# Hand-over from the attention phase to the recurrent scan, and the order of vector work at the end of each sweep

A Trainium2 kernel in raw Bass, reviewed for correctness before it was run.

## The reference

~~~python
import numpy as np
import jax
import jax.numpy as jnp
def _softmax(x, axis=-1):
    return jax.nn.softmax(x, axis=axis)
def _gelu(x):
    return jax.nn.gelu(x, approximate=True)
def _silu(x):
    return jax.nn.silu(x)
def _sigmoid(x):
    return jax.nn.sigmoid(x)
def _layernorm(x, axis=-1, eps=1e-05):
    m = jnp.mean(x, axis=axis, keepdims=True)
    v = jnp.var(x, axis=axis, keepdims=True)
    return (x - m) / jnp.sqrt(v + eps)
def _scatter_add(tgt, idx, src, axis=0):
    return tgt.at[idx].add(src)
def _segment_sum(src, seg, n):
    return jax.ops.segment_sum(src, seg, n)
kernel_name = 'mk_adaln_attn_ffn_d1_seqx_r2_e4ecda'
def setup_inputs(seed: int=0):
    np.random.seed(seed)
    _w = jnp.asarray
    def _rec_inputs():
        import jax
        import jax.numpy as jnp
        _rk = jax.random.key(seed)
        x = -0.000125 + 0.9999 * jax.random.normal(jax.random.fold_in(_rk, 1), (2, 2048, 512), jnp.float32)
        _lenS = 2048 - jax.random.randint(jax.random.fold_in(_rk, 7), (2,), 0, max(1, 2048 // 4) + 1, jnp.int32)
        _lenS2 = 2048 - jax.random.randint(jax.random.fold_in(_rk, 8), (2,), 0, max(1, 2048 // 4) + 1, jnp.int32)
        cond_1024 = 0.00513981 + 1.0024 * jax.random.normal(jax.random.fold_in(_rk, 11), (2, 512), jnp.float32)
        return (x, cond_1024)
    x, cond_1024 = _rec_inputs()
    def _L0_cond_setup():
        import jax, jax.numpy as jnp
        import numpy as np
        IN_FEATURES = 512
        OUT_FEATURES = 512
        BATCH = 32
        SEQ = 512
        EPS = 1e-08
        key = jax.random.key(seed)
        k1, k2, k3 = jax.random.split(key, 3)
        Efou = jax.random.normal(k1, (BATCH, SEQ, IN_FEATURES), dtype=jnp.float32)
        y = jax.random.normal(k2, (BATCH, IN_FEATURES), dtype=jnp.float32)
        weight = jax.random.normal(k3, (IN_FEATURES, OUT_FEATURES), dtype=jnp.float32)
        return {'Efou': Efou, 'y': y, 'weight': weight}
    _L0_cond_all = _L0_cond_setup()
    _L0_cond_in = {k: v for k, v in _L0_cond_all.items() if k in ('weight',)}
    del _L0_cond_all
    def _L0_attn_setup():
        import jax, jax.numpy as jnp
        import numpy as np
        D_MODEL = 512
        N_HEADS = 16
        D_HEAD = D_MODEL // N_HEADS
        WIN = 128
        NEG_INF = -1e+30
        def _band_mask(nb: int):
            ti = jnp.arange(WIN)[:, None]
            tj = jnp.arange(2 * WIN)[None, :]
            base = (tj >= ti + 1) & (tj <= ti + WIN)
            first = base & (tj >= WIN)
            rest = jnp.broadcast_to(base, (nb - 1, WIN, 2 * WIN))
            return jnp.concatenate([first[None], rest], axis=0)
        key = jax.random.key(seed)
        k1, k2, k3 = jax.random.split(key, 3)
        B, L = (4, 2048)
        x = jax.random.normal(k1, (B, L, D_MODEL), dtype=jnp.float32)
        w_qkv = jax.random.normal(k2, (D_MODEL, 3 * D_MODEL), dtype=jnp.float32) * (1.0 / np.sqrt(D_MODEL))
        w_out = jax.random.normal(k3, (D_MODEL, D_MODEL), dtype=jnp.float32) * (1.0 / np.sqrt(D_MODEL))
        return {'x': x, 'w_qkv': w_qkv, 'w_out': w_out}
    _L0_attn_all = _L0_attn_setup()
    _L0_attn_in = {k: v for k, v in _L0_attn_all.items() if k in ('w_qkv', 'w_out')}
    del _L0_attn_all
    def _L0_cond2_setup():
        import jax, jax.numpy as jnp
        import numpy as np
        N, T, D, H = (128, 256, 512, 512)
        key = jax.random.key(seed)
        k1, k2, k3, k4 = jax.random.split(key, 4)
        x = jax.random.normal(k1, (N, T, D), dtype=jnp.float32)
        h0 = jax.random.normal(k2, (N, H), dtype=jnp.float32)
        Wx = jax.random.normal(k3, (D, H), dtype=jnp.float32) / np.sqrt(D)
        Wh = jax.random.normal(k4, (H, H), dtype=jnp.float32) / np.sqrt(H)
        b = jnp.zeros((H,), dtype=jnp.float32)
        return {'x': x, 'h0': h0, 'Wx': Wx, 'Wh': Wh, 'b': b}
    _L0_cond2_all = _L0_cond2_setup()
    _L0_cond2_in = {k: v for k, v in _L0_cond2_all.items() if k in ('Wx', 'Wh', 'b')}
    del _L0_cond2_all
    def _L0_ffn_setup():
        import jax, jax.numpy as jnp
        import numpy as np
        HIDDEN = 512
        INTER = 2048
        key = jax.random.key(seed)
        k1, k2, k3, k4, k5 = jax.random.split(key, 5)
        hidden_states = jax.random.normal(k1, (4, 1024, HIDDEN), dtype=jnp.float32)
        W1 = jax.random.normal(k2, (HIDDEN, INTER), dtype=jnp.float32) * (1.0 / np.sqrt(HIDDEN))
        b1 = jax.random.normal(k3, (INTER,), dtype=jnp.float32) * 0.02
        W2 = jax.random.normal(k4, (INTER, HIDDEN), dtype=jnp.float32) * (1.0 / np.sqrt(INTER))
        b2 = jax.random.normal(k5, (HIDDEN,), dtype=jnp.float32) * 0.02
        return {'hidden_states': hidden_states, 'W1': W1, 'b1': b1, 'W2': W2, 'b2': b2}
    _L0_ffn_all = _L0_ffn_setup()
    _L0_ffn_in = {k: v for k, v in _L0_ffn_all.items() if k in ('W1', 'b1', 'W2', 'b2')}
    del _L0_ffn_all
    return {'x': x, 'cond_1024': cond_1024, 'L0_cond_weight': _L0_cond_in['weight'], 'L0_attn_w_qkv': _L0_attn_in['w_qkv'], 'L0_attn_w_out': _L0_attn_in['w_out'], 'L0_cond2_Wx': _L0_cond2_in['Wx'], 'L0_cond2_Wh': _L0_cond2_in['Wh'], 'L0_cond2_b': _L0_cond2_in['b'], 'L0_ffn_W1': _L0_ffn_in['W1'], 'L0_ffn_b1': _L0_ffn_in['b1'], 'L0_ffn_W2': _L0_ffn_in['W2'], 'L0_ffn_b2': _L0_ffn_in['b2']}
def reference(x, cond_1024, L0_cond_weight, L0_attn_w_qkv, L0_attn_w_out, L0_cond2_Wx, L0_cond2_Wh, L0_cond2_b, L0_ffn_W1, L0_ffn_b1, L0_ffn_W2, L0_ffn_b2):
    import jax
    import jax.numpy as jnp
    def _L0_cond_ref(Efou, y, weight):
        import jax, jax.numpy as jnp
        import numpy as np
        IN_FEATURES = 512
        OUT_FEATURES = 512
        BATCH = 32
        SEQ = 512
        EPS = 1e-08
        scale = 1.0 / np.sqrt(np.float32(weight.shape[0]))
        ys = y * scale
        d = jax.lax.rsqrt(jnp.einsum('bi,io->bo', ys * ys, weight * weight) + EPS)
        out = jnp.einsum('bsi,io->bso', Efou * ys[:, None, :], weight) * d[:, None, :]
        return out
    def _L0_attn_ref(x, w_qkv, w_out):
        import jax, jax.numpy as jnp
        import numpy as np
        D_MODEL = 512
        N_HEADS = 16
        D_HEAD = D_MODEL // N_HEADS
        WIN = 128
        NEG_INF = -1e+30
        def _band_mask(nb: int):
            ti = jnp.arange(WIN)[:, None]
            tj = jnp.arange(2 * WIN)[None, :]
            base = (tj >= ti + 1) & (tj <= ti + WIN)
            first = base & (tj >= WIN)
            rest = jnp.broadcast_to(base, (nb - 1, WIN, 2 * WIN))
            return jnp.concatenate([first[None], rest], axis=0)
        B, L, D = x.shape
        nb = L // WIN
        qkv = (x @ w_qkv).reshape(B, L, 3, N_HEADS, D_HEAD)
        q, k, v = (qkv[:, :, 0], qkv[:, :, 1], qkv[:, :, 2])
        def to_blocks(t):
            return t.transpose(0, 2, 1, 3).reshape(B, N_HEADS, nb, WIN, D_HEAD)
        qb, kb, vb = (to_blocks(q), to_blocks(k), to_blocks(v))
        zero_blk = jnp.zeros_like(kb[:, :, :1])
        k_kv = jnp.concatenate([jnp.concatenate([zero_blk, kb[:, :, :-1]], axis=2), kb], axis=3)
        v_kv = jnp.concatenate([jnp.concatenate([zero_blk, vb[:, :, :-1]], axis=2), vb], axis=3)
        scale = 1.0 / np.sqrt(D_HEAD)
        scores = jnp.einsum('bhnqd,bhnkd->bhnqk', qb, k_kv) * scale
        scores = jnp.where(_band_mask(nb), scores, NEG_INF)
        attn = jax.nn.softmax(scores, axis=-1)
        ob = jnp.einsum('bhnqk,bhnkd->bhnqd', attn, v_kv)
        out = ob.reshape(B, N_HEADS, L, D_HEAD).transpose(0, 2, 1, 3).reshape(B, L, D)
        return out @ w_out
    def _L0_cond2_ref(x, h0, Wx, Wh, b):
        import jax, jax.numpy as jnp
        import numpy as np
        N, T, D, H = (128, 256, 512, 512)
        xp = jnp.einsum('ntd,dh->nth', x, Wx) + b
        def step(prev_h, xp_t):
            next_h = jnp.tanh(xp_t + prev_h @ Wh)
            return (next_h, next_h)
        _, h = jax.lax.scan(step, h0, jnp.swapaxes(xp, 0, 1))
        return jnp.swapaxes(h, 0, 1)
    def _L0_ffn_ref(hidden_states, W1, b1, W2, b2):
        import jax, jax.numpy as jnp
        import numpy as np
        HIDDEN = 512
        INTER = 2048
        h = jax.nn.relu(jnp.einsum('bsh,hi->bsi', hidden_states, W1) + b1)
        return jnp.einsum('bsi,ih->bsh', h, W2) + b2
    x = x + _L0_attn_ref(_L0_cond_ref(x, cond_1024, L0_cond_weight), L0_attn_w_qkv, L0_attn_w_out)
    x = x + _L0_ffn_ref(_L0_cond2_ref(x, cond_1024, L0_cond2_Wx, L0_cond2_Wh, L0_cond2_b), L0_ffn_W1, L0_ffn_b1, L0_ffn_W2, L0_ffn_b2)
    return x
_drawn_inputs = setup_inputs
def setup_inputs(seed=0):
    import zlib
    import numpy as np
    out = dict(_drawn_inputs(seed))
    spreads = {'L0_cond2_b': (0.0, 0.1)}
    factors = {'L0_ffn_b1': 4.463, 'L0_ffn_b2': 3.248}
    for name, (base, spread) in spreads.items():
        noise = np.random.default_rng([zlib.crc32(name.encode()), seed]).standard_normal(out[name].shape)
        drawn = base * np.exp(spread * noise) if base else spread * noise
        out[name] = jnp.asarray(drawn.astype(out[name].dtype))
    for name, factor in factors.items():
        out[name] = (out[name] * factor).astype(out[name].dtype)
    return out
~~~

## The kernel before

This version passed the check below.

Parts that the change does not touch are left out, as marked.

~~~python
from contextlib import ExitStack
import concourse.bass as bass
from concourse import mybir
P = 128
F32 = mybir.dt.float32
F32R = mybir.dt.float32r
I32 = mybir.dt.int32
I8 = mybir.dt.int8
ALU = mybir.AluOpType
ACT = mybir.ActivationFunctionType
AX_X = mybir.AxisListType.X
NEG_INF = -1e30
EPS = 1e-8
STATE_TOLERANCE = 2.0 ** -17
KB = 1024
SPLIT = ("xT", "x1T", "cT", "q", "k", "oT")
SBUF_FROM, SBUF_TO = 16512, 229344
class Item:
    def __init__(self, name):
        self.name, self.use, self.split = name, None, None
        self.kind, self.w = name.rstrip("_")[:-1], int(name.rstrip("_")[-1])
class Plan:
    def __init__(self, slots, rounds, round_splits, use0, split0):
        self.slots, self.items = [[Item(name) for name in names] for names in slots], {}
        self.first_use, self.rounds, self.first_split, self.use0 = 2 * rounds, rounds, round_splits, use0
        self.last = False
        use, split = use0, split0
        for s, row in enumerate(self.slots):
            for item in row:
                self.items[item.name], item.slot = item, s
                if item.kind != "oT":
                    item.use, use = use, use + 1
                if item.kind in SPLIT:
                    item.split, split = split, split + 1
        self.uses, self.splits = use - use0, split - split0
def block_kernel(nc, x, cond, w_cond, w_qkv, w_out, w_x, w_h, b_h, w1, b1, w2, b2, out):
    B, L, D = x.shape
    DC = D // P
    HEAD = 32
    GH = P // HEAD
    WIN = P
    TT = 2 * WIN
    BLK = TT // WIN
    NT = B * L // TT
    TPB = NT // B
    RUN = 32
    COLS = B * L // RUN
    CPB = COLS // B
    CPT = TT // RUN
    MAX_SWEEPS = CPB + 1
    F = w1.shape[1]
    FC = F // P
    TS = 4
    NF = RUN // TS
    HR = 4
    assert COLS == P and D == 512 and WIN == P and TPB % 2 == 0
    SCALE = float(HEAD) ** -0.5
    COND_SCALE = float(D) ** -0.5
    UNITS = BLK * DC
    x_tiles = x.rearrange("b l d -> (b l) d").rearrange("(n q p) d -> n p q d", q=BLK, p=P)
    out_by_run = out.rearrange("b l d -> (b l) d").rearrange("(p t) d -> p t d", t=RUN)
    residual = nc.dram_tensor("residual", (B * L, D), F32, kind="Internal").ap()
    res_tiles = residual.rearrange("(n q p) d -> n p q d", q=BLK, p=P)
    res_by_run = residual.rearrange("(p t) d -> p t d", t=RUN)
    xp_dram = nc.dram_tensor("xp_dram", (NT, P, DC * TT), F32, kind="Internal").ap()
    h_dram = nc.dram_tensor("h_dram", (RUN, P, DC * COLS), F32, kind="Internal").ap()
    def put(name, shape, at, dt=F32):
        n = 4
        for d in shape[1:]:
            n *= d
        assert SBUF_FROM + at + n <= SBUF_TO, (name, at + n)
        return nc.alloc_sbuf_tensor_at(name, shape, dt, offset=SBUF_FROM + at), at + n
    def pair(name, shape, at):
        hi, at = put(name + "_hi", shape, at, F32R)
        lo, at = put(name + "_lo", shape, at, F32R)
        return (hi, lo), at
    R1, R2 = 0, 64 * KB
    w_cond_s, a = pair("w_cond", [P, DC, D], R1)
    w_qkv_s, a = pair("w_qkv", [P, DC, 3 * D], a)
    assert a == R2
    w_out_s, a = pair("w_out", [P, DC, D], R2)
    w_x_s, a = pair("w_x", [P, DC, D], a)
    x_nat = [None, None]
    x_nat[0], a = put("x_nat0", [P, BLK, D], a)
    x_nat[1], a = put("x_nat1", [P, BLK, D], a)
    x1_nat, a = put("x1_nat", [P, BLK, D], a)
    x1T_at = a
    x1T, a = pair("x1T", [P, DC, TT], a)
    cT_at = a
    cT, a = pair("cT", [P, DC, TT], a)
    kT, a = pair("kT", [P, DC, 4, P], a)
    v_nat, a = put("v_nat", [P, 4, D], a)
    qT, a = pair("qT", [P, DC, TT], a)
    xT, a = pair("xT", [P, DC, TT], a)
    own_at = a
    own_T, prev_T, probs = [], [], []
    for group, name, n in ((own_T, "own_T", 2), (prev_T, "prev_T", 2), (probs, "probs", 4)):
        if group is probs:
            probs_at = a
        for i in range(n):
            t, a = put(f"{name}{i}", [P, GH, P], a)
            group.append(t)
    oT, a = pair("oT", [P, DC, P], a)
    ident, a = put("ident", [P, P], a)
    own_mask, a = put("own_mask", [P, P], a)
    prev_mask, a = put("prev_mask", [P, P], a)
    xp_stage, a = put("xp_stage", [P, DC, TT], a)
    stage_v, a = put("stage_v", [P, DC, D], a)
    stage_own, stage_probs, stage_q = (put(name, [P, DC, D], at)[0] for name, at in (
        ("stage_own", own_at), ("stage_probs", probs_at), ("stage_q", x1T_at)))
    mix_end = a
    w_sq = (x1_nat, xp_stage)
    xp, _ = put("xp", [P, DC, COLS, RUN], R1)
    w1_hi_sb, a = put("w1_hi_sb", [P, DC, F], R2, F32R)
    states, a = put("states", [P, HR, DC, COLS], a)
    pre, a = put("pre", [P, 2, DC, COLS], a)
    starts, a = put("starts", [P, DC, COLS], a)
    drift, a = put("drift", [P, DC, COLS], a)
    w2_stage = [None] * FC
    for m in (FC - 2, FC - 1):
        w2_stage[m], a = put(f"w2_stage{m}", [P, D], a)
    assert a == cT_at
    w_h_sb, a = put("w_h_sb", [P, DC, D], a)
    w1_lo_sb, a = put("w1_lo_sb", [P, DC, F], a, F32R)
    w1_s = (w1_hi_sb, w1_lo_sb)
    w1_stage = [None, None]
    w1_stage[0], w1_stage_end = put("w1_stage0", [P, F], a)
    w1_stage[1], a = put("w1_stage1", [P, F], w1_stage_end)
    w2_stage_at = a
    for m in range(FC - 2):
        w2_stage[m], a = put(f"w2_stage{m}", [P, D], a)
    scan_end = a
    w2_s, a = pair("w2", [P, FC, D], R1)
    assert a == R2
    h_s, hid_s = [None, None], [None] * 4
    h_s[0], a = pair("h0", [P, TS, DC, COLS], R2 + 32 * KB)
    h_in_sb, a = put("h_in_sb", [P, TS, DC, COLS], w1_stage_end - 8 * KB)
    assert a == w1_stage_end
    a = cT_at
    for i in range(2):
        hid_s[i], a = pair(f"hid{i}", [P, TS * COLS], a)
    a = w1_stage_end
    for i in range(2, 4):
        hid_s[i], a = pair(f"hid{i}", [P, TS * COLS], a)
    assert a == w2_stage_at
    h_s[1], a = pair("h1", [P, TS, DC, COLS], a)
    res_in, a = put("res_in", [P, TS, D], a)
    y_out = [None, None]
    y_out[0], a = put("y_out0", [P, D], a)
    y_out[1], a = put("y_out1", [P, D], a)
    assert a <= scan_end
    a = scan_end
    hid_tmp = [None, None]
    hid_tmp[0], a = put("hid_tmp0", [P, TS * COLS], a)
    hid_tmp[1], a = put("hid_tmp1", [P, TS * COLS], a)
    b2_rows, a = put("b2_rows", [P, D], a)
    a = max(mix_end, a)
    own_pred, a = put("own_pred", [P, P], a, I8)
    small = {}
    for name, shape in (("ones", [P, 1]), ("cond_T", [P, DC, B]), ("bh_T", [P, DC]), ("b1_T", [P, FC]),
                        ("ys", [P, DC, B]), ("ys_sq", [P, DC, B]), ("demod", [P, DC, B]), ("ys_tile", [P, NT, DC]),
                        ("demod_tile", [P, NT, DC]), ("before_tile", [P, NT // 2]), ("ys_now", [P, DC]),
                        ("demod_now", [P, DC]), ("before_now", [P, 1]), ("neg_max", [P, 4, GH]),
                        ("row_max", [P, 4, GH]), ("row_sum", [P, 4, GH]), ("row_inv", [P, 4, GH]),
                        ("worst", [P, 1]), ("off", [P, 1])):
        small[name], a = put(name, shape, (a + 31) // 32 * 32)
    (ones, cond_T, bh_T, b1_T, ys, ys_sq, demod, ys_tile, demod_tile, before_tile, ys_now, demod_now, before_now,
     neg_max, row_max, row_sum, row_inv, worst, off) = small.values()
    sweep_on, a = put("sweep_on", [1, 1], (a + 31) // 32 * 32, I32)
    with ExitStack() as ctx:
        def sem(name):
            return ctx.enter_context(nc.semaphore(name))
        ps = ctx.enter_context(nc.psum_tensor("ps", [P, 8, 512], F32))
# ... lines 174 to 189 left out
        demod_set = sem("demod_set")
        work_full = sem("work_full")
        work_empty = [sem("work_empty0"), sem("work_empty1")]
        split_hi = sem("split_hi")
# ... lines 194 to 204 left out
        res_out = sem("res_out")
        xp_out = sem("xp_out")
        xp_in = sem("xp_in")
        w_h_in = sem("w_h_in")
# ... lines 209 to 238 left out
        SET_IDENT, SET_ALL = 10, 12
# ... lines 240 to 244 left out
        STAGED_AFTER = {4: 1, 5: 2}
        WEIGHTS = len(parts)
        LAG_T, LAG_V = 4, 5
        CREDIT = 4
        SLOTS = UNITS + LAG_V
        FL = 2
        H_AT = 12
        MID = [["v1_", "x1T0", "x1T1"], [], ["xp0", "xT0"], ["xp1", "xT1"], ["cT0"], ["cT1"], ["k0"], ["k1"],
               ["oT0", "q0"], [], ["q1"], ["out0"], ["oT1", "v0", "out1"]]
        FIRST = [["xT0", "xT1"], ["cT0"], ["cT1"], [], ["k0"], ["k1"], [], [],
                 ["oT0", "q0"], ["q1"], [], ["out0"], ["oT1", "v0", "out1"]]
        ENDING = [["v1_", "x1T0", "x1T1"], [], ["xp0"], [], [], ["xp1"], [], [],
                  ["oT0"], ["out0"], [], [], ["oT1", "out1"], ["x1T0_", "x1T1_"], ["xp0_", "xp1_"]]
        BEFORE = [["xT0", "xT1"], ["cT0", "cT1"], ["k0", "k1"], ["q0", "q1"], ["v0", "v1"]]
        HALF_AHEAD = ("q1",)
        BEFORE_EXP = ("v", "xT", "x1T", "xp")
        TURNS = ("xT", "x1T")
# ... lines 262 to 265 left out
        SPLIT0 = before.splits + first.splits - mid.splits
        assert mid.uses % 2 == 0 and len(MID) == len(FIRST) == SLOTS
        def plan_of(n, kind):
            if kind == "first":
# ... lines 270 to 273 left out
        def steps_before(n, half):
            return n * 2 * UNITS + half * (DC + 1)
        def emptied(eng, plan, name):
            use = plan.items[name].use
            eng.wait_ge(work_empty[use % 2], 1 + plan.rounds + use // 2 + 1)
        def last_emptied(eng, plan):
            use = plan.use0 - 1
            eng.wait_ge(work_empty[use % 2], 1 + plan.rounds + use // 2 + 1)
        def all_tiles(eng, tile):
            tile(0, 0, "first", 0)
            with eng.Fori(0, (NT - 2) // 2) as it:
                tile(it * 2 + 1, 1, "mid", it + 1)
                tile(it * 2 + 2, 0, "mid", it + 1)
            tile(NT - 1, 1, "last", NT // 2)
        def scores_of(par, u):
            all_s = score_bank[u % 2].rearrange("p b (h k) -> p (b h) k", h=2)
            first, second = all_s[:, :, 0:P], all_s[:, :, P:2 * P]
            return (all_s, second, first) if par == 0 and u < DC else (all_s, first, second)
        LAST = plan_of(NT - 1, "last")
        block = ctx.enter_context(nc.Block())
        @block.sync
        def _(sp):
            sp.sem_inc(res_out, 16)
            sp.sem_inc(xp_out, 16)
            for j in range(HR):
                sp.sem_inc(h_out[j], 16)
# ... lines 300 to 312 left out
            def store_xp(plan, name, n):
                emptied(sp, plan, name)
                sp.dma_start(xp_dram[bass.ds(n, 1)].rearrange("n p f -> (n p) f"),
                             xp_stage[:, :, :].rearrange("p c t -> p (c t)")).then_inc(xp_out, 16)
            def tile(n, par, kind, load):
                plan = plan_of(n, kind)
                if kind == "mid":
                    store_xp(plan, "xp1", n - 1)
                emptied(sp, plan, "out1")
                sp.dma_start(res_tiles[bass.ds(n, 1)].rearrange("n p q d -> (n p) q d"), x1_nat[:, :, :])\
                    .then_inc(res_out, 16)
# ... lines 324 to 326 left out
            tile(0, 0, "first", True)
            with sp.Fori(0, (NT - 4) // 2) as it:
                tile(it * 2 + 1, 1, "mid", True)
                tile(it * 2 + 2, 0, "mid", True)
            tile(NT - 3, 1, "mid", True)
            tile(NT - 2, 0, "mid", False)
            sp.wait_ge(work_full, LAST.first_use + LAST.items["v1_"].use + 1)
            def load_xp(n):
                sp.dma_start(xp[:, :, n * CPT:(n + 1) * CPT, :],
                             xp_dram[n].rearrange("p (c n t) -> p c n t", c=DC, t=RUN)).then_inc(xp_in, 16)
            sp.dma_start(w_h_sb[:, :, :], w_h.rearrange("(c p) n -> p c n", p=P)).then_inc(w_h_in, 16)
            sp.wait_ge(xp_out, 16 + 16 * (NT - 2))
            for n in range(NT - 2):
                load_xp(n)
            tile(NT - 1, 1, "last", False)
            sp.wait_ge(res_out, 16 + 16 * NT)
            def load_h(n, signal):
                sp.dma_start(h_in_sb[:, :, :, :].rearrange("p t c n -> p t (c n)"),
# ... lines 345 to 349 left out
            with sp.While(lambda: sp.snap(again)):
# ... lines 351 to 357 left out
                EARLY = 5
# ... lines 359 to 391 left out
        def _(gp):
# ... lines 393 to 415 left out
            all_tiles(gp, tile)
            emptied(gp, LAST, "xp1_")
            gp.wait_ge(res_out, 16 + 16 * NT)
            gp.wait_ge(xp_out, 16 + 16 * (NT - 2))
            gp.dma_start(b2_rows[:, :], b2.rearrange("(a n) -> a n", a=1).to_broadcast([P, D])).then_inc(b2_in, 16)
            for k in range(2):
# ... lines 422 to 443 left out
        def _(act):
# ... lines 445 to 455 left out
            def full(plan, item):
                act.wait_ge(work_full, plan.first_use + item.use + 1)
            def emit(plan, item, n, par):
                name, w = item.kind, item.w
# ... lines 460 to 465 left out
                full(plan, item)
                bank = work_bank[item.use % 2]
                if name == "xT":
                    for j in range(2):
# ... lines 470 to 487 left out
                elif name == "v":
                    nc.scalar.activation(v_nat[:, 2 * par + w, :], bank, ACT.Copy).then_inc(work_empty[item.use % 2], 1)
                elif name == "xp":
                    if w == 0 and not plan.last:
                        act.wait_ge(xp_out, 16 * n)
                    for j in range(2):
                        c = 2 * w + j
                        if plan.last:
                            k = NT - 1 if item.name[-1] == "_" else NT - 2
                            dst = xp[:, c, k * CPT:(k + 1) * CPT, :].rearrange("p n t -> p (n t)")
                        else:
                            dst = xp_stage[:, c, :]
                        last = nc.scalar.activation(dst, bank[:, j * TT:(j + 1) * TT], ACT.Identity,
                                                    bias=bh_T[:, c:c + 1])
                    last.then_inc(work_empty[item.use % 2], 1)
            act.wait_ge(now_set, 1)
            for i, row in enumerate(before.slots):
# ... lines 505 to 518 left out
            def tile(n, par, kind, half):
                plan = plan_of(n, kind)
                for s in range(len(plan.slots)):
                    row = plan.slots[s]
                    if kind != "last" and s == plan.items["xT0"].slot:
                        act.wait_ge(now_set, n + 2)
                    if row and row[0].name[:2] == "oT":
# ... lines 526 to 531 left out
                    if s < UNITS:
                        U = n * UNITS + s
# ... lines 534 to 549 left out
            with act.While(lambda: act.snap(again)):
                s = act.snap(sweep, min_val=0, max_val=MAX_SWEEPS)
                with act.Fori(0, RUN // HR) as tr:
                    for j in range(HR):
                        G = s * RUN + tr * HR + j
                        act.wait_ge(h_out[j], 16 + (s * (RUN // HR) + tr) * 16)
                        for m in range(DC):
                            act.wait_ge(add_done, G * DC + m + 1)
                            nc.scalar.activation(states[:, j, m, :], pre[:, j % 2, m, :], ACT.Tanh).then_inc(h_done, 1)
                act.wait_ge(flag_ready, s + 2)
                act.reg_add(sweep, sweep, 1)
# ... lines 561 to 589 left out
        def _(dve):
# ... lines 591 to 603 left out
            def lo_part(plan, item, n, par):
                name, w = item.kind, item.w
                if name == "out":
                    dve.wait_ge(work_full, plan.first_use + item.use + 1)
                    if w == 0:
                        dve.wait_ge(res_out, 16 + n * 16)
                    nc.vector.tensor_tensor(x1_nat[:, w, :], work_bank[item.use % 2], x_nat[par][:, w, :], ALU.add)\
                        .then_inc(work_empty[item.use % 2], 1)
                    return
                if item.split is None:
                    return
                dve.wait_ge(split_hi, plan.first_split + item.split + 1)
                if name == "oT":
                    nc.vector.tensor_tensor(oT[1][:, :, :], o_bank, oT[0][:, :, :].bitcast(F32), ALU.subtract)\
                        .then_inc(o_ready, 1)
                    return
                bank = work_bank[item.use % 2]
                if name == "x1T":
                    last = nc.vector.tensor_tensor(x1T[1][:, 2 * w:2 * w + 2, :], bank.rearrange("p (c t) -> p c t", c=2),
# ... lines 623 to 631 left out
                else:
                    dst, factor = (xT, ys_now) if name == "xT" else (cT, demod_now)
                    for j in range(2):
                        c = 2 * w + j
                        last = nc.vector.scalar_tensor_tensor(
                            out=dst[1][:, c, :], in0=bank[:, j * TT:(j + 1) * TT], scalar=factor[:, c:c + 1],
                            in1=dst[0][:, c, :].bitcast(F32), op0=ALU.mult, op1=ALU.subtract)
                last.then_inc(work_empty[item.use % 2], 1)
            dve.wait_ge(cond_in, 16 * B)
            then(nc.vector.tensor_scalar(ys[:, :, :], cond_T[:, :, :], COND_SCALE, None, ALU.mult))
# ... lines 642 to 675 left out
            def tile(n, par, kind, half):
# ... lines 677 to 682 left out
                if par == 0:
                    own(nc.vector.tensor_copy(before_now[:, :], before_tile[:, bass.ds(half, 1)]))
                def max_of(u):
                    dve.wait_ge(scores_done, n * UNITS + u + 1)
                    _, prev, own_s = scores_of(par, u)
                    if par == 0 and u < DC:
                        own(nc.vector.tensor_scalar(prev, prev, before_now[:, 0:1], None, ALU.add))
                    dve.sem_inc(select_gate, 1)
                    own(nc.vector.copy_predicated(prev, own_pred[:, :].unsqueeze(1).to_broadcast([P, GH, P]), own_s))
                    own(nc.vector.reduce_max(row_max[:, u % 4, :], prev, AX_X))
                    nc.vector.tensor_scalar(neg_max[:, u % 4, :], row_max[:, u % 4, :], -SCALE, None, ALU.mult)\
                        .then_inc(max_ready, 1)
                def invert(u):
                    dve.wait_ge(exp_done, CREDIT + n * UNITS + u + 1)
                    nc.vector.reciprocal(row_inv[:, u % 4, :], row_sum[:, u % 4, :]).then_inc(inv_ready, 1)
                def mask(u):
                    dve.wait_ge(turn_done, CREDIT + n * UNITS + u + 1)
                    dve.wait_ge(pv_done, CREDIT + n * UNITS + u - 1)
                    nc.vector.tensor_tensor(own_T[u % 2][:, :, :], turn_bank,
                                            own_mask[:, :].unsqueeze(1).to_broadcast([P, GH, P]), ALU.mult)
                    nc.vector.tensor_tensor(prev_T[u % 2][:, :, :], turn_bank,
                                            prev_mask[:, :].unsqueeze(1).to_broadcast([P, GH, P]), ALU.mult)\
                        .then_inc(masked, 1)
                for s in range(len(plan.slots)):
                    row = plan.slots[s]
                    if kind != "last" and s == plan.items["xT0"].slot:
                        nc.vector.tensor_copy(ys_now[:, :], ys_tile[:, bass.ds(n + 1, 1), :].rearrange("p b c -> p (b c)"))
                        nc.vector.tensor_copy(demod_now[:, :], demod_tile[:, bass.ds(n + 1, 1), :].rearrange("p b c -> p (b c)"))\
                            .then_inc(now_set, 1)
                        dve.wait_ge(now_set, n + 2)
                    if row and row[0].name[:2] == "oT":
                        lo_part(plan, row[0], n, par)
                        row = row[1:]
                    if s < UNITS:
                        max_of(s)
                    for item in row:
                        if item.kind in TURNS:
                            lo_part(plan, item, n, 1 - par)
                    if 0 <= s - 1 < UNITS:
                        invert(s - 1)
                    if kind == "first" and s == 2:
                        w_rest(WEIGHTS - 1)
                    if 0 <= s - LAG_T < UNITS:
                        mask(s - LAG_T)
                    for item in row:
                        if item.kind not in TURNS:
                            lo_part(plan, item, n, par if item.kind == "out" else 1 - par)
            all_tiles(dve, tile)
            emptied(dve, LAST, "xp1_")
            dve.wait_ge(res_out, 16 + 16 * NT)
            dve.wait_ge(xp_out, 16 + 16 * (NT - 2))
            then(nc.vector.memset(starts[:, :, :], 0.0))
            for b in range(B):
                last = nc.vector.tensor_copy(starts[:, :, b * CPB:b * CPB + 1], cond_T[:, :, b:b + 1])
            then(last)
            nc.vector.tensor_copy(states[:, HR - 1, :, :], starts[:, :, :]).then_inc(flag_ready, 1)
            dve.wait_ge(xp_in, 16 * (NT - 2))
            sweep, again = dve.alloc_register("dve_sweep"), dve.alloc_register("dve_again")
            dve.reg_mov(sweep, 0)
            dve.reg_mov(again, 1)
            with dve.While(lambda: dve.snap(again)):
                s = dve.snap(sweep, min_val=0, max_val=MAX_SWEEPS)
                with dve.Fori(0, RUN // HR) as tr:
                    for j in range(HR):
                        G = s * RUN + tr * HR + j
                        for m in range(DC):
                            dve.wait_ge(mm_done, G * DC + m + 1)
                            nc.vector.tensor_tensor(
                                pre[:, j % 2, m, :], ps[:, (j % 2) * DC + m, 0:COLS],
                                xp[:, m, :, bass.ds(tr * HR + j, 1)].rearrange("p n t -> p (n t)"),
                                ALU.add).then_inc(add_done, 1)
                STEPS = B + 4
                ends = states[:, HR - 1, :, :]
                dve.wait_ge(h_done, DC + (s + 1) * RUN * DC)
                for b in range(B):
                    lo = b * CPB
                    nc.vector.tensor_tensor(drift[:, :, lo:lo + CPB - 1], ends[:, :, lo:lo + CPB - 1],
                                            starts[:, :, lo + 1:lo + CPB], ALU.subtract).then_inc(state_step, 1)
                dve.wait_ge(state_step, s * STEPS + B)
                for b in range(B):
                    lo = b * CPB
                    last = nc.vector.tensor_copy(starts[:, :, lo + 1:lo + CPB], ends[:, :, lo:lo + CPB - 1])
                by_b = drift[:, :, :].rearrange("p c (b n) -> p c b n", b=B)[:, :, :, 0:CPB - 1]
                nc.vector.tensor_tensor(by_b, by_b, by_b, ALU.mult).then_inc(state_step, 1)
                dve.wait_ge(state_step, s * STEPS + B + 1)
                nc.vector.tensor_reduce(worst[:, :], by_b, mybir.AxisListType.XYZ, ALU.max).then_inc(state_step, 1)
                dve.wait_ge(state_step, s * STEPS + B + 2)
                nc.vector.tensor_scalar(off[:, :], worst[:, :], STATE_TOLERANCE ** 2, None, ALU.is_gt)\
                    .then_inc(off_ready, 1)
                dve.wait_ge(h_early, (s + 1) * 16)
                for j in range(HR):
                    dve.wait_ge(h_out[j], 16 + (s + 1) * (RUN // HR) * 16)
                nc.vector.tensor_copy(ends, starts[:, :, :]).then_inc(state_step, 1)
                dve.wait_ge(state_step, s * STEPS + B + 3)
                dve.wait_ge(count_ready, s + 1)
                nc.vector.tensor_copy(sweep_on[0:1, 0:1], ps[0:1, 0, 0:1]).then_inc(flag_ready, 1)
                dve.nop().then_inc(state_step, 1)
                dve.wait_ge(flag_ready, s + 2)
                dve.reg_add(sweep, sweep, 1)
                dve.reg_load(again, sweep_on[0:1, 0:1])
            dve.nop().then_inc(scan_over, 1)
            def h_rest(n, par):
                dve.wait_ge(h_hi, n + 1)
                nc.vector.tensor_tensor(h_s[par][1][:, :, :, :].rearrange("p t c n -> p (t c n)"),
                                        h_in_sb[:, :, :, :].rearrange("p t c n -> p (t c n)"),
                                        h_s[par][0][:, :, :, :].rearrange("p t c n -> p (t c n)").bitcast(F32),
                                        ALU.subtract).then_inc(h_lo, 1)
            def ffn_tile(n, par, last):
                for m in range(FC):
                    dve.wait_ge(relu_done, 4 + n * FC + m + 1)
                    dve.wait_ge(hid_used, 4 + n * FC + m - 3)
                    nc.vector.tensor_copy(hid_s[m % 4][0][:, :], hid_tmp[m % 2][:, :]).then_inc(hid_hi, 1)
                    dve.wait_ge(hid_hi, n * FC + m + 1)
                    nc.vector.tensor_tensor(hid_s[m % 4][1][:, :], hid_tmp[m % 2][:, :], hid_s[m % 4][0][:, :].bitcast(F32),
                                            ALU.subtract).then_inc(hid_split, 1)
                    if m == H_AT and not last:
                        h_rest(n + 1, 1 - par)
                for q in range(TS):
                    dve.wait_ge(y_full, n * TS + q + 1)
                    dve.wait_ge(res_b2, n + 1)
                    dve.wait_ge(y_stored[q % 2], 16 + (n * (TS // 2) + q // 2) * 16)
                    nc.vector.tensor_tensor(y_out[q % 2][:, :], ps[:, 4 + q, :], res_in[:, q, :], ALU.add)\
                        .then_inc(y_ready, 1)
            h_rest(0, 0)
            ffn_tile(0, 0, False)
            with dve.Fori(0, (NF - 2) // 2) as it:
                ffn_tile(it * 2 + 1, 1, False)
                ffn_tile(it * 2 + 2, 0, False)
            ffn_tile(NF - 1, 1, True)
        @block.tensor
        def _(pe):
            for j in range(2):
                pe.nop().then_inc(work_empty[j], 1)
            pe.nop().then_inc(turn_done, CREDIT)
            pe.nop().then_inc(pv_done, CREDIT)
            pe.nop().then_inc(hid_used, 4)
            def three(dst, a, b, first, last, at=(0, 0)):
                nc.tensor.matmul(dst, a[0], b[0], start=first, stop=False, tile_position=at)
# ... lines 821 to 841 left out
            def emit(plan, item, par, half, chunks=(0, 1)):
                name, w, bank = item.kind, item.w, work_bank[item.use % 2]
                if 0 in chunks:
                    pe.wait_ge(work_empty[item.use % 2], 1 + plan.rounds + item.use // 2)
                if name == "xT":
                    if w == 0:
                        pe.wait_ge(x_in[par], 16 * (half + 1))
                    last = turn(bank, x_nat[par], w)
                elif name == "cT":
                    if w == 0:
                        emptied(pe, plan, "xT1")
                    last = product(bank, w_cond_s, 0, xT, w)
                elif name == "q":
                    last = product(bank, w_qkv_s, 0, cT, w, chunks)
                elif name == "k":
                    if w == 0:
                        emptied(pe, plan, "cT1")
                    last = product(bank, w_qkv_s, D, cT, w)
                elif name == "v":
# ... lines 861 to 863 left out
                elif name == "x1T":
                    if w == 0 and item.name == "x1T0_":
                        emptied(pe, plan, "out1")
                    elif w == 0:
                        last_emptied(pe, plan)
                    last = turn(bank, x1_nat, w)
                elif name == "xp":
                    if w == 0:
                        emptied(pe, plan, item.name.replace("xp0", "x1T1"))
                    last = product(bank, w_x_s, 0, x1T, w)
                if 1 in chunks:
                    last.then_inc(work_full, 1)
            pe.wait_ge(setup_gps, SET_IDENT)
            for row in before.slots:
# ... lines 878 to 892 left out
            def tile(n, par, kind, half):
# ... lines 894 to 908 left out
                    pe.wait_ge(norm_done, n * UNITS + u + 1)
                    pe.wait_ge(masked, 1 + n * UNITS + u)
                    for r in range(GH):
                        last = nc.tensor.transpose(turn_bank[:, r, :], probs[u % 4][:, r, :], ident[:, :])
                    last.then_inc(turn_done, 1)
                def probs_v(u):
                    q, g = divmod(u, DC)
                    slot = 2 * par + q
                    if u == 0 and kind == "first":
                        last_emptied(pe, plan)
                    elif u == 0:
                        emptied(pe, plan, "v1_")
                    pe.wait_ge(masked, 1 + n * UNITS + u + 1)
                    if g == 0:
                        pe.wait_ge(o_ready, 1 + n * BLK + q)
                    for probs_T, s, first in ((prev_T, (slot - 1) % 4, True), (own_T, slot, False)):
                        for r in range(GH):
                            cols = slice(r * P + g * HEAD, r * P + (g + 1) * HEAD)
                            last = nc.tensor.matmul(o_bank[r * HEAD:(r + 1) * HEAD, g, :], v_nat[:, s, cols],
                                                    probs_T[u % 2][:, r, :], start=first, stop=not first,
                                                    tile_position=(0, r * HEAD))
                    last.then_inc(pv_done, 1)
                for s, row in enumerate(plan.slots):
                    if s < UNITS:
                        scores(s)
                    if s < LAG_T:
                        for item in row:
                            emit(plan, item, 1 - par, half)
                        row = []
                    for item in row:
                        if item.kind in TURNS:
                            emit(plan, item, 1 - par, half)
                    if 0 <= s - LAG_T < UNITS:
                        turn_probs(s - LAG_T)
                    if 0 <= s - LAG_V < UNITS:
                        probs_v(s - LAG_V)
                    for item in row:
                        if item.kind == "oT" or item.kind in TURNS:
                            continue
                        if item.kind == "out":
                            pe.wait_ge(o_ready, 1 + n * BLK + item.w + 1)
                            if kind == "first":
                                pe.wait_ge(w_lo, WEIGHTS)
                        emit(plan, item, 1 - par, half, (1,) if item.name in HALF_AHEAD else (0, 1))
                    for item in sum(plan.slots[s + 1:s + 2], []):
                        if item.name in HALF_AHEAD:
                            emit(plan, item, 1 - par, half, (0,))
            all_tiles(pe, tile)
            pe.wait_ge(w_h_in, 16)
            pe.wait_ge(flag_ready, 1)
            sweep, again = pe.alloc_register("pe_sweep"), pe.alloc_register("pe_again")
            pe.reg_mov(sweep, 0)
            pe.reg_mov(again, 1)
            order = [(m, k) for m in (0, 1) for k in range(DC - 1)] + [(0, DC - 1), (1, DC - 1)] + \
                    [(m, k) for m in range(2, DC) for k in range(DC)]
            with pe.While(lambda: pe.snap(again)):
                s = pe.snap(sweep, min_val=0, max_val=MAX_SWEEPS)
                with pe.Fori(0, RUN // HR) as tr:
                    for j in range(HR):
                        G = s * RUN + tr * HR + j
                        waited = 0
                        for m, k in order:
                            if k >= waited:
                                pe.wait_ge(h_done, G * DC + k + 1)
                                waited = k + 1
                            ins = nc.tensor.matmul(ps[:, (j % 2) * DC + m, 0:COLS], w_h_sb[:, k, m * P:(m + 1) * P],
                                                   states[:, (j - 1) % HR, k, :], start=(k == 0), stop=(k == DC - 1))
                            if k == DC - 1:
                                ins.then_inc(mm_done, 1)
                pe.wait_ge(off_ready, s + 1)
                nc.tensor.matmul(ps[0:1, 0, 0:1], off[:, :], ones[:, :], start=True, stop=True).then_inc(count_ready, 1)
                pe.wait_ge(flag_ready, s + 2)
                pe.reg_add(sweep, sweep, 1)
                pe.reg_load(again, sweep_on[0:1, 0:1])
            pe.wait_ge(w1_lo, DC)
            def ffn_tile(n, par, first):
                for i in range(FC + FL):
                    if i < FC:
                        m = i
                        if m == 0:
                            pe.wait_ge(h_lo, n + 1)
                        pe.wait_ge(relu_done, n * FC + m + 1)
                        for k in range(DC):
                            ins = three(ps[:, m % 4, :].rearrange("p (t n) -> p t n", t=TS),
                                        [p[:, k, m * P:(m + 1) * P] for p in w1_s],
                                        [p[:, :, k, :] for p in h_s[par]], k == 0, k == DC - 1)
                        ins.then_inc(hid_full, 1)
                    if i >= FL:
                        m = i - FL
                        if m == 0:
                            pe.wait_ge(y_ready, 1 + n * TS)
                        if first:
                            pe.wait_ge(w2_lo, m + 1)
                        pe.wait_ge(hid_split, 2 + n * FC + m + 1)
                        for q in range(TS):
                            ins = three(ps[:, 4 + q, :], [p[:, q * P:(q + 1) * P] for p in hid_s[m % 4]],
                                        [p[:, m, :] for p in w2_s], m == 0, m == FC - 1)
# ... lines 1006 to 1016 left out
_INS = ["x", "cond_1024", "L0_cond_weight", "L0_attn_w_qkv", "L0_attn_w_out", "L0_cond2_Wx", "L0_cond2_Wh",
        "L0_cond2_b", "L0_ffn_W1", "L0_ffn_b1", "L0_ffn_W2", "L0_ffn_b2"]
def kernel(**inputs):
# ... lines 1020 to 1025 left out
    for name in _INS:
        a = _np.ascontiguousarray(inputs[name])
        arrays[f"in_{name}_dram"] = a
        args.append(nc.dram_tensor(f"in_{name}_dram", a.shape, _mybir.dt.from_np(a.dtype), kind="ExternalInput").ap())
    out = nc.dram_tensor("out_dram", inputs["x"].shape, _mybir.dt.float32, kind="ExternalOutput").ap()
# ... lines 1031 to 1034 left out
~~~

## The change

The scan should start sooner. `starts` and `drift` move onto the memory of `x1_nat`, and `pre` moves onto the high half of `x1T`, so the vector engine can prepare the first state while the last `xp` products are still running. The tensor engine now waits itself for the last two `xp` banks to be drained. At the end of each sweep the convergence test is computed first, and the shift of the run-end states into `starts` follows it, so that `off_ready` is raised earlier.

~~~diff
--- before.py
+++ after.py
@@ -112,11 +112,12 @@
     w_sq = (x1_nat, xp_stage)
     xp, _ = put("xp", [P, DC, COLS, RUN], R1)
     w1_hi_sb, a = put("w1_hi_sb", [P, DC, F], R2, F32R)
     states, a = put("states", [P, HR, DC, COLS], a)
-    pre, a = put("pre", [P, 2, DC, COLS], a)
     starts, a = put("starts", [P, DC, COLS], a)
     drift, a = put("drift", [P, DC, COLS], a)
+    assert a == x1T_at
+    pre, a = put("pre", [P, 2, DC, COLS], a)
     w2_stage = [None] * FC
     for m in (FC - 2, FC - 1):
         w2_stage[m], a = put(f"w2_stage{m}", [P, D], a)
     assert a == cT_at
@@ -727,11 +728,10 @@
                     for item in row:
                         if item.kind not in TURNS:
                             lo_part(plan, item, n, par if item.kind == "out" else 1 - par)
             all_tiles(dve, tile)
-            emptied(dve, LAST, "xp1_")
+            dve.wait_ge(work_full, LAST.first_use + LAST.items["x1T1_"].use + 1)
             dve.wait_ge(res_out, 16 + 16 * NT)
-            dve.wait_ge(xp_out, 16 + 16 * (NT - 2))
             then(nc.vector.memset(starts[:, :, :], 0.0))
             for b in range(B):
                 last = nc.vector.tensor_copy(starts[:, :, b * CPB:b * CPB + 1], cond_T[:, :, b:b + 1])
             then(last)
@@ -758,18 +758,18 @@
                     lo = b * CPB
                     nc.vector.tensor_tensor(drift[:, :, lo:lo + CPB - 1], ends[:, :, lo:lo + CPB - 1],
                                             starts[:, :, lo + 1:lo + CPB], ALU.subtract).then_inc(state_step, 1)
                 dve.wait_ge(state_step, s * STEPS + B)
-                for b in range(B):
-                    lo = b * CPB
-                    last = nc.vector.tensor_copy(starts[:, :, lo + 1:lo + CPB], ends[:, :, lo:lo + CPB - 1])
                 by_b = drift[:, :, :].rearrange("p c (b n) -> p c b n", b=B)[:, :, :, 0:CPB - 1]
                 nc.vector.tensor_tensor(by_b, by_b, by_b, ALU.mult).then_inc(state_step, 1)
                 dve.wait_ge(state_step, s * STEPS + B + 1)
                 nc.vector.tensor_reduce(worst[:, :], by_b, mybir.AxisListType.XYZ, ALU.max).then_inc(state_step, 1)
                 dve.wait_ge(state_step, s * STEPS + B + 2)
                 nc.vector.tensor_scalar(off[:, :], worst[:, :], STATE_TOLERANCE ** 2, None, ALU.is_gt)\
                     .then_inc(off_ready, 1)
+                for b in range(B):
+                    lo = b * CPB
+                    last = nc.vector.tensor_copy(starts[:, :, lo + 1:lo + CPB], ends[:, :, lo:lo + CPB - 1])
                 dve.wait_ge(h_early, (s + 1) * 16)
                 for j in range(HR):
                     dve.wait_ge(h_out[j], 16 + (s + 1) * (RUN // HR) * 16)
                 nc.vector.tensor_copy(ends, starts[:, :, :]).then_inc(state_step, 1)
@@ -953,8 +953,10 @@
                     for item in sum(plan.slots[s + 1:s + 2], []):
                         if item.name in HALF_AHEAD:
                             emit(plan, item, 1 - par, half, (0,))
             all_tiles(pe, tile)
+            emptied(pe, LAST, "xp0_")
+            emptied(pe, LAST, "xp1_")
             pe.wait_ge(w_h_in, 16)
             pe.wait_ge(flag_ready, 1)
             sweep, again = pe.alloc_register("pe_sweep"), pe.alloc_register("pe_again")
             pe.reg_mov(sweep, 0)
~~~

## The check

The check is the build for the chip, then a run in the instruction-level simulator with its race detector on. The run must end, and the outputs must be finite and agree with the reference within bounds. The ways it can end:

A. it passes
B. a data race: two accesses to the same memory (SBUF, PSUM or DRAM) that nothing orders, a PSUM bank conflict among them
C. a semaphore race: a wait that different increments can meet, or an increment or clear that is not ordered with a wait and can change what the wait sees
D. deadlock or hang: instructions wait on each other for ever, whether the build finds the cycle, the simulator stops, or the run times out
E. NaN or inf turns up in an output or on the way
F. wrong values: finite, but they differ from the reference by more than the check allows
G. a read of memory that was never written or still holds another tile's data, or an access out of bounds
H. the build refuses the kernel: no space, an operand or instruction that the hardware rules do not allow, or a check of the builder such as low-precision accumulation
I. the chip stops the program with an error

## The review, before the run

**Layout.** `states` ends at 104 KB, `starts` takes 104–106 and `drift` 106–108. That is `x1T_at`, so the new assert holds. `pre` takes 108–112 and the two `w2_stage` tiles 112–116, which is `cT_at`. Nothing later moves.

**`starts` on `x1_nat`.** Its last readers are the residual store and the transposes `x1T0_` and `x1T1_`. `dve.wait_ge(res_out, 16 + 16 * NT)` covers the stores. The new `work_full` wait uses the same formula as `full()`, and tensor-engine instructions complete in order, so both transposes are over. The vector engine's own `out` writes are ordered through `work_empty`, the tensor engine's wait on `out1`, and `work_full`. Safe.

**First state on `x_nat1`.** Its last readers are the `out` additions and older transposes, covered by the same chain. Safe.

**`pre` on the high half of `x1T`.** It is first written after `mm_done`. The scan matmuls follow the `xp1_` product in tensor-engine program order, so the reads of `x1T` are over. Safe.

**`xp` for the last two tiles.** ScalarE writes them and then raises `work_empty`. The tensor engine waits with `emptied(pe, LAST, "xp0_")` and `emptied(pe, LAST, "xp1_")`, multiplies and raises `mm_done`; only then does VectorE read `xp`. The other 14 tiles are covered by `xp_in`. Safe.

**PSUM.** The scan writes all eight banks. ScalarE's last reads are the two work banks, one per parity, and both are awaited. VectorE's last reads precede its `flag_ready` increment. Safe.

**Dropped `xp_out` wait.** In the scan VectorE writes nothing over `xp_stage`; the loads into `xp` wait for `xp_out` on the sync queue. Safe.

**Counts.** `state_step` still rises by B drifts, one product, one reduction, one copy and one nop, which is `STEPS = B + 4`. No wait value changes, and no cycle appears: the tensor engine waits on ScalarE work that depends only on matmuls already issued.

**Sweep end, the least trusted place.** The shift copies write `starts[:, :, lo + 1:lo + CPB]` and carry no increment. The next VectorE instruction, `nc.vector.tensor_copy(ends, starts[:, :, :])`, reads those bytes and overwrites `ends`, which the copies read.

In the old order the copies stood before the product on `by_b`. Its `state_step` increment was awaited at `s * STEPS + B + 1`, and the reduction's at `B + 2`. In-order completion made those waits cover the copies too.

Now the copies come after the `off` instruction, the last to raise anything. With B = 2, sweep 0 waits for 3 and then 4 before `off`, and both values are reached without the copies. `off_ready` is raised before them.

The waits left between are `h_early` and `h_out[j]`. Those count DMA stores of the states and a load of them back, which should follow ScalarE's `h_done` rather than the copies, though part of the sync code is left out. The wait for `s * STEPS + B + 3` comes after the read. So no completion orders the write of `starts` before the read of `starts`.

The Trainium skill's page "VectorE: DVE Perf Modes" states that a VectorE result read by the next VectorE instruction without a semaphore can be stale, and that the drain between them is no fence. The kernel follows that rule elsewhere: `then(last)` before the first copy of `starts` into `states`, `hid_hi` before the low split, and `own(...)` around the chain in `max_of`. The shown code has no uncovered read-after-write on VectorE that would suggest the detector tolerates one.

On a time line the DMA waits probably give the copies time to land, so values would likely be right. A detector that goes by ordering should still report the pair at the end of the first sweep. The doubt is whether it counts two instructions of one engine.

**Numerics.** The arithmetic is the same; `off` depends only on `drift`, taken before `starts` changes.

Chances: A 19%, B 74%, C 2%, D 1%, E 0.5%, F 2%, G 0.5%, H 0.5%, I 0.5%.

Forecast: B.

## The result

The version failed with a data race.

~~~text
RaceCondition: Single-core race (core 0)
READ(starts_92) without proper synchronization with prior op WRITE(starts_92) which is DVE instruction #1285, but this READ is only synchronized with DVE instructions through #1283.
Prior Instruction I-2818 : DVE TensorCopy out=[dt.float32@starts_92_set+1:[[512, 128], [128, 4], [1, 63]]] in=[dt.float32@states_91_set+1536:[[2048, 128], [128, 4], [1, 63]]] 
Current Instruction I-2833 : DVE TensorCopy wait:S[h_out3]>=R[DVE_tmp_2827] out=[dt.float32@states_91_set+1536:[[2048, 128], [1, 512]]] in=[dt.float32@starts_92_set:[[512, 128], [1, 512]]]  update:S[state_step]++1
~~~

## The repair

A later version passed the same check. Against the failing version:

~~~diff
--- before.py
+++ after.py
@@ -745,41 +745,43 @@
                 with dve.Fori(0, RUN // HR) as tr:
                     for j in range(HR):
                         G = s * RUN + tr * HR + j
                         for m in range(DC):
                             dve.wait_ge(mm_done, G * DC + m + 1)
                             nc.vector.tensor_tensor(
                                 pre[:, j % 2, m, :], ps[:, (j % 2) * DC + m, 0:COLS],
                                 xp[:, m, :, bass.ds(tr * HR + j, 1)].rearrange("p n t -> p (n t)"),
                                 ALU.add).then_inc(add_done, 1)
-                STEPS = B + 4
+                STEPS = B + 5
                 ends = states[:, HR - 1, :, :]
                 dve.wait_ge(h_done, DC + (s + 1) * RUN * DC)
                 for b in range(B):
                     lo = b * CPB
                     nc.vector.tensor_tensor(drift[:, :, lo:lo + CPB - 1], ends[:, :, lo:lo + CPB - 1],
                                             starts[:, :, lo + 1:lo + CPB], ALU.subtract).then_inc(state_step, 1)
                 dve.wait_ge(state_step, s * STEPS + B)
                 by_b = drift[:, :, :].rearrange("p c (b n) -> p c b n", b=B)[:, :, :, 0:CPB - 1]
                 nc.vector.tensor_tensor(by_b, by_b, by_b, ALU.mult).then_inc(state_step, 1)
                 dve.wait_ge(state_step, s * STEPS + B + 1)
                 nc.vector.tensor_reduce(worst[:, :], by_b, mybir.AxisListType.XYZ, ALU.max).then_inc(state_step, 1)
                 dve.wait_ge(state_step, s * STEPS + B + 2)
                 nc.vector.tensor_scalar(off[:, :], worst[:, :], STATE_TOLERANCE ** 2, None, ALU.is_gt)\
                     .then_inc(off_ready, 1)
                 for b in range(B):
                     lo = b * CPB
                     last = nc.vector.tensor_copy(starts[:, :, lo + 1:lo + CPB], ends[:, :, lo:lo + CPB - 1])
+                last.then_inc(state_step, 1)
+                dve.wait_ge(state_step, s * STEPS + B + 3)
                 dve.wait_ge(h_early, (s + 1) * 16)
                 for j in range(HR):
                     dve.wait_ge(h_out[j], 16 + (s + 1) * (RUN // HR) * 16)
                 nc.vector.tensor_copy(ends, starts[:, :, :]).then_inc(state_step, 1)
-                dve.wait_ge(state_step, s * STEPS + B + 3)
+                dve.wait_ge(state_step, s * STEPS + B + 4)
                 dve.wait_ge(count_ready, s + 1)
                 nc.vector.tensor_copy(sweep_on[0:1, 0:1], ps[0:1, 0, 0:1]).then_inc(flag_ready, 1)
                 dve.nop().then_inc(state_step, 1)
                 dve.wait_ge(flag_ready, s + 2)
                 dve.reg_add(sweep, sweep, 1)
                 dve.reg_load(again, sweep_on[0:1, 0:1])
             dve.nop().then_inc(scan_over, 1)
             def h_rest(n, par):
                 dve.wait_ge(h_hi, n + 1)
~~~

## Which parts matter

Each of these was run through the same check:

- only the part of the repair at lines 754 to 754 (from `STEPS = B + 4`) of the failing version: failed with a data race, as before
- only the part of the repair at lines 772 to 772 (from `dve.wait_ge(h_early, (s + 1) * 16)`) of the failing version: failed with a data race ("RaceCondition: Single-core race (core 0) / READ(drift_93) without proper synchronization with prior op WRITE(drift_93) which is DVE instruction #1418, but this READ is only synchronized with DVE instructions through #1417. / Prior Instruction I-2803 : DVE TensorTensor out=[dt.float32@drift_93_set+64:[[512, 128], [128, 4], [1, 63]]] in=[dt.float32@states_91_set+1600:[[2048, 128], [128, 4], [1, 63]], dt.float32@starts_92_set+65:[[512, 128], [128, 4], [1, 63]]] op=AluOpType.subtract  update:S[state_step]++1")
- only the part of the repair at lines 776 to 776 (from `dve.wait_ge(state_step, s * STEPS + B + 3)`) of the failing version: failed with a data race, as before
- the repair without its part at lines 754 to 754 (from `STEPS = B + 4`) of the failing version: failed with a data race ("RaceCondition: Single-core race (core 0) / READ(drift_93) without proper synchronization with prior op WRITE(drift_93) which is DVE instruction #1418, but this READ is only synchronized with DVE instructions through #1417. / Prior Instruction I-2803 : DVE TensorTensor out=[dt.float32@drift_93_set+64:[[512, 128], [128, 4], [1, 63]]] in=[dt.float32@states_91_set+1600:[[2048, 128], [128, 4], [1, 63]], dt.float32@starts_92_set+65:[[512, 128], [128, 4], [1, 63]]] op=AluOpType.subtract  update:S[state_step]++1")
- the repair without its part at lines 772 to 772 (from `dve.wait_ge(h_early, (s + 1) * 16)`) of the failing version: failed with a data race, as before
- the repair without its part at lines 776 to 776 (from `dve.wait_ge(state_step, s * STEPS + B + 3)`) of the failing version: passed the check

## Why

**The fault.** At the end of each sweep the change moved two copies, one for each b, below the `off` instruction:

`last = nc.vector.tensor_copy(starts[:, :, lo + 1:lo + CPB], ends[:, :, lo:lo + CPB - 1])`

They raise no semaphore. The next vector instruction after them reads what they wrote:

`nc.vector.tensor_copy(ends, starts[:, :, :]).then_inc(state_step, 1)`

Only waits on `h_early` and `h_out[j]` stand in between.

**Before the change.** The copies stood ahead of the product on `by_b`. That product and the reduction raise `state_step`, and vector waits for B + 1 and B + 2 follow them. Vector instructions complete in order, so those waits covered the copies without naming them. After the move the last vector completion awaited is the reduction, at `s * STEPS + B + 2`. The wait for B + 3 comes after the read.

**The message.** The prior write goes to `starts_92_set+1` and reads `states_91_set+1536`, so it is the copy with b = 0. If the reduction is #1283, then `off` is #1284 and this copy is #1285. That fits "synchronized with DVE instructions through #1283". The awaited `h_out3` adds no later vector instruction.

The partial runs confirm the numbering. Without waits and the nop, one sweep has 32 × 4 additions, 2 drifts, the product, the reduction, `off`, 2 shift copies, the copy into `ends` and the copy into `sweep_on`. That is 137. The b = 1 drift of trip s = 0 would be #1281 and that of s = 1 #1418, the number in the other message. The race therefore lies in the first sweep.

**What the repair does.**
- Line 772 puts an increment on the last copy and waits for it at B + 3. In-order completion makes it cover both copies. Without this part the run fails as before.
- Line 754 makes `STEPS` equal to the seven increments a sweep now has. With 772 but `STEPS = B + 4`, the counter stands at 7 after the first sweep, and the second waits for 6 + 2 = 8. The b = 0 drift alone reaches 8, so the product reads the b = 1 drift uncovered. That is the message printed: #1418, synchronized only through #1417.
- Line 776 is not needed for the check: the repair without it passed. The wait for B + 3 is then already met by the shift copies and no longer says that the copy into `ends` is done. The later `flag_ready` wait still covers that copy, since the `sweep_on` copy that raises it completes after it. The line restores the meaning of the wait.

So 754 and 772 together are the cure. They order the read after the write's completion and do not merely silence the check. The moved buffers, the changed waits before the scan and the two added `emptied(pe, ...)` lines are untouched by the repair and passed with it.

**Not settled.** The copy into `ends` also overwrites bytes that the shift copies read; no message concerns that pair. Some parts alone would leave counts that can never be met: with 754 only, the second sweep would wait for 9 with 8 reachable. Those runs stopped at the race first, so no hang was seen. Putting the copies back ahead of the product, with the rest of the change kept, was not run.

## On a chip

It might do harm. The page "VectorE: DVE Perf Modes" in the Trainium skill reports that a vector copy of the tail of a tile which the instruction just before it wrote, with no semaphore between, sees the last columns stale. If the waits on `h_early` and `h_out[j]` are already met, the copy into `ends` follows the b = 1 copy in the same way. But it reads all of `starts` and reaches that copy's last columns late, so the page does not settle whether any would enter `ends` stale. If one did, the next sweep would start from a wrong state. This rests on that page and the code; nothing was run on a chip.

## The review in hindsight

The review was right in letter and place. The deciding step was to ask, after the move, which increment the shift copies still stood in front of: "Now the copies come after the `off` instruction, the last to raise anything." It then put numbers on the waits for B + 1 and B + 2 and showed both are reached without the copies. It also judged, with part of the sync code left out, that the `h_early` and `h_out[j]` waits count DMAs that should not depend on the shift copies.

The open doubt, whether the detector "counts two instructions of one engine", is settled by the message: both instructions are on DVE. Its guess that the pair would show at the end of the first sweep agrees with the instruction numbers. Its remark that "values would likely be right" was not tested by any run.

## What to carry to other kernels

When an instruction that raises no semaphore is moved, find the later increment and wait that used to cover it through in-order completion, and check that one still stands between it and its first reader. This holds for two instructions of one vector queue as well, and waits on other events such as DMA stores do not replace it unless those events themselves wait for the instruction's completion. When the fix adds an increment inside a loop, raise the per-trip step count too: here the stale `STEPS` passed the first sweep and raced in the second.
